# Five-stage network of attention and routed-expert blocks over 1024 tokens

A Trainium2 kernel in raw Bass, and a series of changes to it. Each change is traced through the code, then its result is given.

The kernel keeps the residual `c.x` in SBUF as 8 tiles of 128 tokens by 256 features and sends it through `head_attention`, `causal_block`, `routed_block`, `quantised_attention` and `threshold_block`. Each stage opens blocks in which every engine runs its own instruction stream, and counting semaphores order the streams. Many loops over tiles, pairs or chunks alternate between two or four buffers; `in_pairs` emits the first two trips, and an odd or peeled end, in Python and the rest in a `Fori` loop with a register index. Many matrix products split an operand into a high part made by the scalar engine and a low remainder made by the pool or vector engine, then add three passes from `PASSES` in PSUM. `norm_to_feature_major` turns normalised tiles to feature-major layout through `z` and `ps`, and `add_feature_major` turns a block's output back and adds it.

## The inputs

The reference program's inputs, by name, type and shape:

~~~text
x: float32 [4, 256, 256]
ctx_2048: float32 [4, 256, 256]
L0_xattn_Wq: float32 [256, 256]
L0_xattn_bq: float32 [256]
L0_xattn_Wk: float32 [256, 256]
L0_xattn_bk: float32 [256]
L0_xattn_Wv: float32 [256, 256]
L0_xattn_bv: float32 [256]
L0_xattn_Wo: float32 [256, 256]
L0_xattn_bo: float32 [256]
L0_ffn_positions: int32 [2, 128]
L0_ffn_ln1_w: float32 [256]
L0_ffn_ln2_w: float32 [256]
L0_ffn_q_w: float32 [3072, 256]
L0_ffn_kv_w: float32 [4160, 256]
L0_ffn_o_w: float32 [256, 2048]
L0_ffn_gate_w: float32 [16, 256]
L0_ffn_w1: float32 [16, 352, 256]
L0_ffn_w2: float32 [16, 256, 176]
L0_ffn_sh_gu_w: float32 [704, 256]
L0_ffn_sh_down_w: float32 [256, 352]
L1_xattn_Wq: float32 [256, 256]
L1_xattn_bq: float32 [256]
L1_xattn_Wkv: float32 [256, 512]
L1_xattn_bkv: float32 [512]
L1_xattn_Wp: float32 [256, 256]
L1_xattn_bp: float32 [256]
L1_ffn_gate_weight: float32 [32, 256]
L1_ffn_gate_up_proj: float32 [32, 192, 256]
L1_ffn_down_proj: float32 [32, 256, 96]
~~~

## The kernel

This version passes the check below. Parts that the changes do not touch are left out, as marked.

~~~python
from contextlib import ExitStack
import numpy as np
import concourse.bass as bass
from concourse import mybir
from concourse.alu_op_type import AluOpType as ALU
F32 = mybir.dt.float32
F32R = mybir.dt.float32r
BF16 = mybir.dt.bfloat16
I16 = mybir.dt.int16
ACT = mybir.ActivationFunctionType
AX = mybir.AxisListType
P = 128
B, S, D = 4, 256, 256
T = B * S
NT = T // P
NC = D // P
H, HD = 16, 16
HALF = 512
NHALF = T // HALF
class Counter:
    def __init__(self, engine, sem):
        self.engine, self.sem, self.n = engine, sem, 0
# ... lines 23 to 26 left out
class Core:
# ... lines 28 to 30 left out
    def sb(self, name, shape, dtype=F32, ctx=None):
        return (ctx or self.ctx).enter_context(self.nc.sbuf_tensor(name, shape, dtype))
    def ps(self, name, shape, dtype=F32, ctx=None):
        return (ctx or self.ctx).enter_context(self.nc.psum_tensor(name, shape, dtype))
    def sem(self, name):
        return self.ctx.enter_context(self.nc.semaphore(name))
# ... lines 37 to 42 left out
    def column(self, tensor, t):
        return tensor[:, t:t + 1] if isinstance(t, int) else tensor[:, bass.ds(t, 1)]
def f32(ap):
    return ap.bitcast(F32)
def load_constants(c):
# ... lines 48 to 50 left out
    with nc.Block() as block:
        @block.sync
        def _(sp):
            sp.dma_start(c.x[:], c.dram["x"]).then_inc(loaded, 16)
            sp.dma_start(c.ident[:], c.dram["ident"]).then_inc(loaded, 16)
            sp.dma_start(c.vecs[:], c.dram["vecs"]).then_inc(loaded, 16)
            sp.wait_ge(loaded, 48)
        @block.vector
        def _(dve):
            dve.wait_ge(loaded, 48)
            nc.vector.tensor_copy(c.ident_bf[:], c.ident[:]).then_inc(prepared, 1)
            nc.vector.memset(c.ones[:], 1.0).then_inc(prepared, 1)
            dve.wait_ge(prepared, 2)
def row_statistics(c, name, src, eps=1e-5, second_eps=None):
    nc = c.nc
    stats_done, root_done, own = c.sem(name + "_var"), c.sem(name + "_root"), c.sem(name + "_own")
    with nc.Block() as block:
        @block.vector
        def _(dve):
            step = Counter(dve, own)
            for t in range(NT):
                ins = nc.vector.bn_stats(c.bn[:, t, :], src[:, t, :])
            step.after(ins)
            for t in range(NT):
                ins = nc.vector.bn_aggr(c.mean_var[:, t, :], c.bn[:, t, :])
            step.after(ins)
            step.after(nc.vector.tensor_scalar(c.stat[:, 0, :], c.mean_var[:, :, 1], eps, None, ALU.add))
            inverse_root(c, dve, step, stats_done, root_done, 1, c.stat[:, 0, :], c.rstd[:])
            step.after(nc.vector.scalar_tensor_tensor(out=c.shift[:], in0=c.mean_var[:, :, 0], scalar=-1.0,
                                                      in1=c.rstd[:], op0=ALU.mult, op1=ALU.mult))
            if second_eps is not None:
                step.after(nc.vector.tensor_tensor(c.stat[:, 0, :], c.mean_var[:, :, 1], c.rstd[:], ALU.mult))
                step.after(nc.vector.tensor_tensor(c.stat[:, 0, :], c.stat[:, 0, :], c.rstd[:], ALU.mult))
                step.after(nc.vector.tensor_scalar(c.stat[:, 0, :], c.stat[:, 0, :], second_eps, None, ALU.add))
                inverse_root(c, dve, step, stats_done, root_done, 2, c.stat[:, 0, :], c.rms[:])
        @block.scalar
        def _(act):
            for n in range(1 if second_eps is None else 2):
                act.wait_ge(stats_done, n + 1)
                nc.scalar.activation(c.stat[:, 1, :], c.stat[:, 0, :], ACT.Sqrt).then_inc(root_done, 1)
# ... lines 91 to 101 left out
POOL_HEADS = 5
def head_attention(c):
    nc = c.nc
    row_statistics(c, "ha_norm", c.x)
    with ExitStack() as ctx:
# ... lines 107 to 152 left out
        with nc.Block() as block:
            @block.sync
            def _(sp):
                sp.dma_start(w[:], c.dram["ha_w"]).then_inc(w_loaded, 16)
                sp.dma_start(bias[:], c.dram["ha_bias"]).then_inc(w_loaded, 16)
                def front(t, k):
                    if not (isinstance(t, int) and t < 2):
                        sp.wait_ge(qkv_done, t - 1)
                    sp.dma_start(cT[k][:], c.dram["ctx_tiles"][t]).then_inc(ctx_loaded[k], 16)
                tiles(sp, front, lambda t, k, first: None)
            @block.scalar
            def _(act):
                def front(t, k):
                    nc.scalar.activation(xn[k][:], c.x[:, t, :], ACT.Identity, scale=c.column(c.rstd, t),
                                         bias=c.column(c.shift, t)).then_inc(normed, 1)
                    act.wait_ge(x_turned, t + 1)
                    nc.scalar.activation(xT[k][:].rearrange("p c t -> p (c t)"), psT[:],
# ... lines 170 to 175 left out
                    nc.scalar.activation(vT[k][:].rearrange("p d g -> p g d"),
                                         psKV[:, D:2 * D].rearrange("p (g d) -> p g d", g=H),
                                         ACT.Copy).then_inc(qkv_ready, 1)
                def back(t, k, first):
                    act.wait_ge(sub_done, t + 1)
                    nc.scalar.activation(ex[:], sc[:], ACT.Exp).then_inc(exp_done, 1)
# ... lines 182 to 186 left out
            def _(pe):
                pe.wait_ge(w_loaded, 32)
                def front(t, k):
                    pe.wait_ge(normed, t + 1)
                    pe.wait_ge(xT_ready, t)
                    for n in range(NC):
# ... lines 193 to 205 left out
                def slot_loads(t, k):
                    return (t - k) // 2 * 16 + 16 if isinstance(t, int) else (t - k) * 8 + 16
                def back(t, k, first):
                    pe.wait_ge(at_ready, t + 1)
                    for n in range(NC):
# ... lines 211 to 232 left out
            @block.gpsimd
            def _(pool):
                def back(t, k, first):
                    pool.wait_ge(qkv_ready, t + 1)
                    pool.wait_ge(at_ready, t)
                    products(nc.gpsimd, 0, POOL_HEADS, k, *qk_operands(0, POOL_HEADS, k)).then_inc(qk_pool, 1)
                    pool.wait_ge(prob_ready, t + 1)
                    products(nc.gpsimd, 0, POOL_HEADS, k, *pv_operands(0, POOL_HEADS, k)).then_inc(pv_pool, 1)
                tiles(pool, lambda t, k: None, back)
            @block.vector
            def _(dve):
                def residual(t):
                    nc.vector.tensor_tensor(c.x[:, t, :], c.x[:, t, :], psO[:], ALU.add).then_inc(added, 1)
                def back(t, k, first):
                    steps = 0
                    def after(ins):
# ... lines 249 to 273 left out
                    nc.vector.tensor_reduce(at[k][:], prod[:].rearrange("p h (d g) -> p h d g", d=HD), AX.X,
                                            ALU.add).then_inc(at_ready, 1)
                tiles(dve, lambda t, k: None, back)
                dve.wait_ge(out_done, NT)
                residual(NT - 1)
def causal_block(c):
    nc = c.nc
    row_statistics(c, "cb_norm", c.x, second_eps=1e-6)
    scaled, tile_step = c.sem("cb_scaled"), c.sem("cb_tile_step")
    with nc.Block() as block:
        @block.vector
        def _(dve):
            nc.vector.tensor_tensor(c.scale2[:], c.rstd[:], c.rms[:], ALU.mult).then_inc(scaled, 1)
            nc.vector.tensor_tensor(c.shift2[:], c.shift[:], c.rms[:], ALU.mult).then_inc(scaled, 1)
            dve.wait_ge(scaled, 2)
    def keep_normed(pool, t):
        nc.gpsimd.tensor_scalar(c.hid[:, t, :], c.x[:, t, :], c.column(c.rstd, t), c.column(c.shift, t),
                                ALU.mult, ALU.add).then_inc(tile_step, 1)
    norm_to_feature_major(c, "cb_turn", c.x, c.scale2, c.shift2, gain=0, tile_work=keep_normed)
    causal_attention(c)
    add_feature_major(c, "cb_out", c.out_t, c.hid)
PASSES = ((0, 0), (0, 1), (1, 0))
def in_pairs(engine, n, body, peel_last=False):
    straight = n % 2 or (2 if peel_last else 0)
    body(0, 0)
    body(1, 1)
    with engine.Fori(0, (n - 2 - straight) // 2) as i:
        for j in range(2):
            body(i * 2 + (2 + j), j)
    for t in range(n - straight, n):
        body(t, t % 2)
def loads_of_slot(t, k):
    return ((t - k) // 2 + 1) * 16 if isinstance(t, int) else (t - k) * 8 + 16
def norm_to_feature_major(c, name, src, scale, shift, gain=None, tile_work=None):
    nc = c.nc
    with ExitStack() as ctx:
        z = [c.sb(f"{name}_z{k}", [P, D], ctx=ctx) for k in range(2)]
        ps = [c.ps(f"{name}_ps{k}", [P, NC, P], ctx=ctx) for k in range(2)]
        (normed, turned, hi_done, lo_done), start = c.shared_sems("norm", ("normed", "turned", "hi", "lo"))
        def token(t):
            return slice(t * P, (t + 1) * P) if isinstance(t, int) else bass.ds(t * P, P)
        with nc.Block() as block:
            @block.scalar
            def _(act):
                def split_hi(t, k):
                    act.wait_ge(turned, start + t + 1)
                    for n in range(NC):
                        g = 1.0 if gain is None else c.vecs[:, gain + n:gain + n + 1]
                        ins = nc.scalar.activation(c.fT[0][:, n, token(t)], ps[k][:, n, :], ACT.Copy, scale=g)
                    ins.then_inc(hi_done, 1)
                def body(t, k):
                    nc.scalar.activation(z[k][:], src[:, t, :], ACT.Identity, scale=c.column(scale, t),
                                         bias=0.0 if shift is None else c.column(shift, t)).then_inc(normed, 1)
                    if not (isinstance(t, int) and t == 0):
                        split_hi(t - 1, 1 - k)
                in_pairs(act, NT, body)
                split_hi(NT - 1, 1)
            @block.tensor
            def _(pe):
                def body(t, k):
                    pe.wait_ge(normed, start + t + 1)
                    if not (isinstance(t, int) and t < 2):
                        pe.wait_ge(lo_done, start + t - 1)
                    for n in range(NC):
                        ins = nc.tensor.transpose(ps[k][:, n, :], z[k][:, n * P:(n + 1) * P], c.ident[:])
                    ins.then_inc(turned, 1)
                in_pairs(pe, NT, body)
            @block.vector
            def _(dve):
                def body(t, k):
                    dve.wait_ge(hi_done, start + t + 1)
                    for n in range(NC):
                        hi, lo = f32(c.fT[0][:, n, token(t)]), c.fT[1][:, n, token(t)]
                        if gain is None:
                            ins = nc.vector.tensor_tensor(lo, ps[k][:, n, :], hi, ALU.subtract)
                        else:
                            ins = nc.vector.scalar_tensor_tensor(
                                out=lo, in0=ps[k][:, n, :], scalar=c.vecs[:, gain + n:gain + n + 1], in1=hi,
                                op0=ALU.mult, op1=ALU.subtract)
                    ins.then_inc(lo_done, 1)
                in_pairs(dve, NT, body)
            if tile_work:
                @block.gpsimd
                def _(pool):
                    for t in range(NT):
                        tile_work(pool, t)
def add_feature_major(c, name, acc, dst, extra=None):
    nc = c.nc
    with ExitStack() as ctx:
        ps = [c.ps(f"{name}_ps{k}", [P, D], ctx=ctx) for k in range(4)]
        (turned, added), start = c.shared_sems("add", ("turned", "added"))
        base = c.sem(name + "_base") if extra is not None else None
        with nc.Block() as block:
            @block.tensor
            def _(pe):
                for t in range(NT):
                    if t >= 4:
                        pe.wait_ge(added, start + t - 3)
                    for n in range(NC):
                        ins = nc.tensor.transpose(ps[t % 4][:, n * P:(n + 1) * P], acc[:, n, t * P:(t + 1) * P],
                                                  c.ident[:])
                    ins.then_inc(turned, 1)
            if extra is not None:
                @block.gpsimd
                def _(pool):
                    for t in range(NT):
                        nc.gpsimd.tensor_tensor(dst[:, t, :], dst[:, t, :], extra[:, t, :], ALU.add).then_inc(base, 1)
            @block.vector
            def _(dve):
                for t in range(NT):
                    dve.wait_ge(turned, start + t + 1)
                    if extra is not None:
                        dve.wait_ge(base, t + 1)
                    nc.vector.tensor_tensor(dst[:, t, :], dst[:, t, :], ps[t % 4][:], ALU.add).then_inc(added, 1)
NH, DH, QHD = 16, 128, 192
PAIRS = NH // 2
QSCALE = float(QHD) ** -0.5
def causal_attention(c):
    nc = c.nc
    with ExitStack() as ctx:
# ... lines 394 to 439 left out
        def pairs(engine, body):
            with engine.Fori(0, PAIRS - 1) as p:
                body(p, False)
            body(PAIRS - 1, True)
        with nc.Block() as block:
            @block.sync
            def _(sp):
                sp.dma_start(mask_raw[:], c.dram["mask"]).then_inc(mask_loaded, 16)
                sp.dma_start(raw[:], c.dram["ca_w"][0]).then_inc(qkv_loaded, 16)
                sp.dma_start(raw_o[:], c.dram["ca_wo"][0]).then_inc(wo_loaded, 16)
                with sp.Fori(0, PAIRS - 1) as p:
                    sp.wait_ge(w_lo, p * 4 + 3)
                    sp.dma_start(raw[:], c.dram["ca_w"][p + 1]).then_inc(qkv_loaded, 16)
                    sp.wait_ge(w_lo, p * 4 + 4)
                    sp.dma_start(raw_o[:], c.dram["ca_wo"][p + 1]).then_inc(wo_loaded, 16)
            @block.gpsimd
            def _(pool):
                def split(part, count):
                    pool.wait_ge(w_hi, count)
                    if part == 3:
                        out, a, hi = wo[1][:], raw_o[:], f32(wo[0][:])
                    else:
                        out, a, hi = w[1][:, part], raw[:, part], f32(w[0][:, part])
                    nc.gpsimd.tensor_tensor(out, a, hi, ALU.subtract).then_inc(w_lo, 1)
                for part in range(3):
                    split(part, part + 1)
                def body(p, last):
                    for u in range(8):
                        k = u % 2
                        pool.wait_ge(inv_done, p * 8 + (u + 1))
                        nc.gpsimd.tensor_tensor(e[k][:, 0:P], e[k][:, 0:P], inv[:, k, 0:1].to_broadcast([P, P]),
                                                ALU.mult)
                        nc.gpsimd.tensor_tensor(e[k][:, P:], e[k][:, P:], inv[:, k, 1:2].to_broadcast([P, 2 * P]),
                                                ALU.mult).then_inc(p_done, 1)
                        if u == 0:
                            split(3, p * 4 + 4)
                        elif u < 4 and not last:
                            split(u - 1, p * 4 + (4 + u))
                pairs(pool, body)
            @block.scalar
            def _(act):
                nc.scalar.activation(dummy[:], c.ones[:, 0:1], ACT.Exp).then_inc(exp_done, 1)
                def split(part, p):
                    if part == 3:
                        act.wait_ge(wo_loaded, p * 16 + 16)
                        act.wait_ge(out_done, p * 4)
                        nc.scalar.activation(wo[0][:], raw_o[:], ACT.Copy).then_inc(w_hi, 1)
                    else:
                        act.wait_ge(qkv_loaded, p * 16 + 16)
                        nc.scalar.activation(w[0][:, part], raw[:, part], ACT.Copy).then_inc(w_hi, 1)
# ... lines 490 to 518 left out
                        if s in (8, 9) and not last:
                            for j in (2 * (s - 8), 2 * (s - 8) + 1):
                                evacuate(p + 1, j)
                    if not last:
                        for j in range(4, 12):
                            evacuate(p + 1, j)
                pairs(act, body)
            @block.tensor
            def _(pe):
                def project(p, j):
                    if j >= 4:
                        pe.wait_ge(proj_lo, p * 12 + (j - 3))
                    b, m = bank[j % 4], j // 4
                    if j < 8:
                        h, half = j // 2 % 2, j % 2
                        for n, (x, y) in enumerate(PASSES):
                            for ch in range(NC):
                                ins = nc.tensor.matmul(b[:], w[x][:, m, ch, h * DH:(h + 1) * DH],
                                                       c.fT[y][:, ch, half * HALF:(half + 1) * HALF],
                                                       start=(n + ch == 0), stop=(n == 2 and ch == NC - 1))
                    else:
                        for i in range(2):
                            t = 2 * (j - 8) + i
                            for n, (x, y) in enumerate(PASSES):
                                for ch in range(NC):
                                    ins = nc.tensor.matmul(b[:, i * 2 * DH:(i + 1) * 2 * DH],
                                                           c.fT[y][:, ch, t * P:(t + 1) * P], w[x][:, 2, ch, :],
                                                           start=(n + ch == 0), stop=(n == 2 and ch == NC - 1))
                    ins.then_inc(proj_done, 1)
# ... lines 548 to 577 left out
                def output(p, last):
                    pe.wait_ge(oT_lo, p * 4 + 4)
                    pe.wait_ge(w_lo, p * 4 + 4)
                    for j in range(4):
                        if last:
                            pe.wait_ge(out_added, PAIRS * 4 - 4)
                        else:
                            pe.wait_ge(proj_lo, p * 12 + (24 - 3 + j))
                        ch, half = j // 2, j % 2
                        for n, (x, y) in enumerate(PASSES):
                            for h in range(2):
                                ins = nc.tensor.matmul(bank[j][:], wo[x][:, h, ch * P:(ch + 1) * P],
                                                       oT[y][:, h, half * HALF:(half + 1) * HALF],
                                                       start=(n + h == 0), stop=(n == 2 and h == 1))
                        ins.then_inc(out_done, 1)
                pe.wait_ge(mask_ready, 2)
                pe.wait_ge(w_lo, 3)
                for j in range(12):
                    project(0, j)
                def body(p, last):
                    pe.wait_ge(proj_lo, p * 12 + 8)
                    for s in range(11):
                        if s < 8:
                            scores(p, s)
                        if s == 3:
                            pe.wait_ge(proj_lo, p * 12 + 12)
                        if s >= 3:
                            weigh(p, s - 3)
                        if 1 <= s < 9:
                            turn(p, s - 1)
                        if s in (8, 9) and not last:
                            if s == 8:
                                pe.wait_ge(w_lo, p * 4 + 7)
                            pe.wait_ge(out_added, p * 4)
                            for j in (2 * (s - 8), 2 * (s - 8) + 1):
                                project(p + 1, j)
                    if not last:
                        for j in range(4, 12):
                            project(p + 1, j)
                    output(p, last)
                pairs(pe, body)
            @block.vector
            def _(dve):
                nc.vector.memset(c.out_t[:], 0.0).then_inc(mask_ready, 1)
                dve.wait_ge(mask_loaded, 16)
                nc.vector.tensor_copy(mask[:], mask_raw[:]).then_inc(mask_ready, 1)
                dve.wait_ge(mask_ready, 2)
                def evacuate(p, j):
                    dve.wait_ge(proj_hi, p * 12 + (j + 1))
                    hi, scale = projected(j, 0)
# ... lines 628 to 636 left out
                def body(p, last):
                    for s in range(12):
                        if 1 <= s < 9:
                            k = (s - 1) % 2
                            dve.wait_ge(exp_done, p * 8 + (s + 1))
                            nc.vector.reciprocal(inv[:, k, :], total[:, k, :]).then_inc(inv_done, 1)
                        if 2 <= s < 10:
                            k = (s - 2) % 2
# ... lines 645 to 647 left out
                        if s < 8:
# ... lines 649 to 651 left out
                            nc.vector.tensor_reduce(top[:, k, 1:2], ps_s[k][:, P:], AX.X, ALU.max,
                                                    negate=True).then_inc(top_done, 1)
                        if s >= 5 and s % 2 == 1:
                            b = (s - 5) // 2
# ... lines 656 to 665 left out
                    for j in range(4):
                        ch, half = j // 2, j % 2
                        dst = c.out_t[:, ch, half * HALF:(half + 1) * HALF]
                        dve.wait_ge(out_done, p * 4 + (j + 1))
                        dve.wait_ge(out_added, p * 4)
                        nc.vector.tensor_tensor(dst, dst, bank[j][:], ALU.add).then_inc(out_added, 1)
                pairs(dve, body)
ROWS = 32
WCOLS = 2 * NC * P + D + P
def top_k_mask(c, dve, step, probs, top, mask, n_experts):
# ... lines 676 to 679 left out
    step.after(nc.vector.tensor_tensor(mask[:], mask[:], probs[:], ALU.not_equal))
def route(c, name, n_experts, top_k, threshold=None, shared=False):
    nc = c.nc
    width = n_experts + 8
    with ExitStack() as ctx:
# ... lines 685 to 702 left out
        with nc.Block() as block:
            @block.sync
            def _(sp):
                sp.dma_start(gate[:], c.dram[name + "_gate"]).then_inc(loaded, 16)
            @block.scalar
            def _(act):
                act.wait_ge(loaded, 16)
                nc.scalar.activation(g[0][:], gate[:], ACT.Copy).then_inc(g_hi, 1)
                act.wait_ge(shifted, 1)
                nc.scalar.activation(experts, experts, ACT.Exp).then_inc(exped, 1)
                for k in range(NHALF):
                    act.wait_ge(turned, k + 1)
                    nc.scalar.activation(c.route_t[0:ROWS, k * HALF:(k + 1) * HALF], ps_w[k][:],
                                         ACT.Copy).then_inc(hi_done, 1)
            @block.tensor
            def _(pe):
                pe.wait_ge(g_lo, 1)
                for t in range(NT):
                    for n, (x, y) in enumerate(PASSES):
                        for ch in range(NC):
                            ins = nc.tensor.matmul(ps_l[:, t, :], c.fT[x][:, ch, t * P:(t + 1) * P], g[y][:, ch, :],
                                                   start=(n + ch == 0), stop=(n == 2 and ch == NC - 1))
                ins.then_inc(logits, 1)
                pe.wait_ge(weighted, 1)
                for t in range(NT):
                    k, c0 = t // 4, t % 4 * P
                    ins = nc.tensor.matmul(ps_w[k][:, c0:c0 + P], weights[:, t, :], c.ident[:], start=True, stop=True)
                    if t % 4 == 3:
                        ins.then_inc(turned, 1)
            @block.vector
            def _(dve):
# ... lines 734 to 773 left out
                for k in range(NHALF):
                    dve.wait_ge(hi_done, k + 1)
                    cols = slice(k * HALF, (k + 1) * HALF)
                    nc.vector.tensor_tensor(c.route_t[ROWS:2 * ROWS, cols], ps_w[k][:],
                                            f32(c.route_t[0:ROWS, cols]), ALU.subtract).then_inc(lo_done, 1)
def experts(c, name, n_chunks):
    nc = c.nc
    with ExitStack() as ctx:
# ... lines 782 to 812 left out
        with nc.Block() as block:
            @block.sync
            def _(sp):
                def load(ck, k):
                    if not (isinstance(ck, int) and ck < 2):
                        sp.wait_ge(w_lo, ck - 1)
                    sp.dma_start(raw[k][:], c.dram[name + "_w"][ck]).then_inc(loaded[k], 16)
                in_pairs(sp, n_chunks, load)
            @block.gpsimd
            def _(pool):
                def split(ck, k):
                    pool.wait_ge(w_hi, ck + 1)
                    nc.gpsimd.tensor_tensor(w[k][1][:], raw[k][:], f32(w[k][0][:]), ALU.subtract).then_inc(w_lo, 1)
                in_pairs(pool, n_chunks, split)
            @block.scalar
            def _(act):
                def split(ck, k):
                    act.wait_ge(loaded[k], loads_of_slot(ck, k))
                    if not (isinstance(ck, int) and ck < 2):
                        act.wait_ge(down_done, ck * 2 - 2)
                    nc.scalar.activation(w[k][0][:], raw[k][:], ACT.Copy).then_inc(w_hi, 1)
# ... lines 834 to 836 left out
                def body(ck, k):
                    for h in range(2):
                        n = ck * 2 + h
                        if not zero(n):
                            take_hi(n - 1, 1 - h)
                        act.wait_ge(gate_done, n + 1)
                        nc.scalar.activation(gated[h][:], ps_g[h][:], ACT.Silu).then_inc(silu_done, 1)
                    if not (isinstance(ck, int) and ck == n_chunks - 1):
                        split(ck + 1, 1 - k)
                split(0, 0)
                in_pairs(act, n_chunks, body, peel_last=True)
                take_hi(2 * n_chunks - 1, 1)
                act.wait_ge(down_done, 2 * n_chunks)
                for ch in range(NC):
                    for h in range(NHALF):
                        nc.scalar.activation(c.out_t[:, ch, h * HALF:(h + 1) * HALF], acc[ch][h][:],
                                             ACT.Copy).then_inc(taken, 1)
            @block.tensor
            def _(pe):
                def down_products(n, h, k):
# ... lines 857 to 862 left out
                def body(ck, k):
                    pe.wait_ge(w_lo, ck + 1)
                    for h in range(2):
                        n = ck * 2 + h
                        cols = slice(h * HALF, (h + 1) * HALF)
                        for i, (x, y) in enumerate(PASSES):
                            for ch in range(NC):
                                ins = nc.tensor.matmul(ps_g[h][:], w[k][x][:, gate_up(0, ch)], c.fT[y][:, ch, cols],
                                                       start=(i + ch == 0), stop=(i == 2 and ch == NC - 1))
                        ins.then_inc(gate_done, 1)
                        pe.wait_ge(routed_done, n)
                        nc.tensor.matmul(ps_r[:], w[k][0][0:2 * ROWS, select], c.route_t[:, cols], start=True,
                                         stop=True).then_inc(route_done, 1)
                        pe.wait_ge(inner_done, n)
                        for i, (x, y) in enumerate(PASSES):
                            for ch in range(NC):
                                ins = nc.tensor.matmul(ps_u[:], w[k][x][:, gate_up(1, ch)], c.fT[y][:, ch, cols],
                                                       start=(i + ch == 0), stop=(i == 2 and ch == NC - 1))
                        ins.then_inc(up_done, 1)
                        if not zero(n):
                            down_products(n - 1, 1 - h, k if h == 1 else 1 - k)
# ... lines 884 to 896 left out
                def body(ck, k):
                    for h in range(2):
                        n = ck * 2 + h
                        if not zero(n):
                            take_lo(n - 1, 1 - h)
                        dve.wait_ge(silu_done, n + 1)
                        dve.wait_ge(route_done, n + 1)
                        if not zero(n):
                            dve.wait_ge(inner_done, n)
                        nc.vector.tensor_tensor(routed[h][:], ps_r[:], gated[h][:], ALU.mult).then_inc(routed_done, 1)
                        dve.wait_ge(up_done, n + 1)
                        dve.wait_ge(routed_done, n + 1)
                        if not zero(n):
                            dve.wait_ge(a_lo, n - 1)
                        nc.vector.tensor_tensor(inner[h][:], ps_u[:], routed[h][:], ALU.mult).then_inc(inner_done, 1)
# ... lines 912 to 920 left out
            def _(dve):
                step = Counter(dve, own)
                step.after(nc.vector.tensor_tensor(sq[:], c.hid[:], c.hid[:], ALU.mult))
                step.after(nc.vector.tensor_reduce(c.stat[:, 0, :], sq[:], AX.X, ALU.add))
                step.after(nc.vector.tensor_scalar(c.stat[:, 0, :], c.stat[:, 0, :], 1.0 / D, 1e-6, ALU.mult, ALU.add))
                inverse_root(c, dve, step, squared, root, 1, c.stat[:, 0, :], c.rms[:])
            @block.scalar
            def _(act):
                act.wait_ge(squared, 1)
                nc.scalar.activation(c.stat[:, 1, :], c.stat[:, 0, :], ACT.Sqrt).then_inc(root, 1)
# ... lines 931 to 934 left out
SLOT = 4 * HD
LN255 = float(np.log(255.0))
NPAIR = H // 2
# ... lines 938 to 953 left out
def quantise(c, a):
    nc = c.nc
    with ExitStack() as ctx:
# ... lines 957 to 975 left out
        with nc.Block() as block:
            @block.tensor
            def _(pe):
                for g, (kind, n) in enumerate(groups):
                    if g >= 4:
                        pe.wait_ge(by_act if g % 2 else by_dve, (g - 4) // 2 + 1)
                    for t in range(NT):
                        ins = nc.tensor.transpose(slots[g % 4][:, t * P:(t + 1) * P], source(kind, n, t),
                                                  c.ident_bf[:])
                    ins.then_inc(turned, 1)
            @block.scalar
            def _(act):
                for g in range(1, len(groups), 2):
                    act.wait_ge(turned, g + 1)
                    nc.scalar.activation(target(*groups[g]), slot(g), ACT.Copy).then_inc(by_act, 1)
            @block.vector
            def _(dve):
                for g in range(0, len(groups), 2):
                    dve.wait_ge(turned, g + 1)
                    nc.vector.tensor_copy(target(*groups[g]), slot(g)).then_inc(by_dve, 1)
def project_in(c, a, ctx, q_rows, k_rows, v_cols):
# ... lines 997 to 1018 left out
    with nc.Block() as block:
        @block.sync
        def _(sp):
            sp.dma_start(w_raw[:], c.dram["qa_w"]).then_inc(loaded, 16)
            sp.dma_start(ctx_raw[:], c.dram["ctx_t"]).then_inc(loaded, 16)
            sp.dma_start(bias[:], c.dram["qa_bias"]).then_inc(loaded, 16)
        @block.gpsimd
        def _(pool):
            pool.wait_ge(hi_done, 2)
            nc.gpsimd.tensor_tensor(w[1][:], w_raw[:, :, 0:3 * D], f32(w[0][:]), ALU.subtract).then_inc(lo_done, 1)
            nc.gpsimd.tensor_tensor(a.wp[1][:], w_raw[:, :, 3 * D:], f32(a.wp[0][:]), ALU.subtract).then_inc(lo_done, 1)
            pool.wait_ge(hi_done, 3)
            nc.gpsimd.tensor_tensor(cT[1][:], ctx_raw[:], f32(cT[0][:]), ALU.subtract).then_inc(lo_done, 1)
        @block.scalar
        def _(act):
            act.wait_ge(loaded, 48)
            nc.scalar.activation(w[0][:], w_raw[:, :, 0:3 * D], ACT.Copy).then_inc(hi_done, 1)
            nc.scalar.activation(a.wp[0][:], w_raw[:, :, 3 * D:], ACT.Copy).then_inc(hi_done, 1)
            nc.scalar.activation(cT[0][:], ctx_raw[:], ACT.Copy).then_inc(hi_done, 1)
            for j in range(8):
                act.wait_ge(done, j + 1)
                dst = (qf, kf)[j // 4][:, (j % 4) * 2 * H:(j % 4 + 1) * 2 * H, :]
                nc.scalar.activation(dst.rearrange("p h d -> p (h d)"), bank[j][:], ACT.Copy).then_inc(out, 1)
            for j in range(4):
                act.wait_ge(done, j + 9)
                ch, half = j // 2, j % 2
                nc.scalar.activation(vf[:, ch, half * HALF:(half + 1) * HALF], bank[j][:], ACT.Identity,
                                     bias=c.vecs[:, 4 + ch:5 + ch]).then_inc(out, 1)
        @block.tensor
        def _(pe):
            pe.wait_ge(lo_done, 1)
            for m in range(2):
                if m == 1:
                    pe.wait_ge(lo_done, 3)
                src = (c.fT, cT)[m]
                for t in range(NT):
# ... lines 1055 to 1108 left out
def attend(c, a):
    nc = c.nc
    LAG_T, LAG_V = 2, 3
    with ExitStack() as ctx:
# ... lines 1113 to 1143 left out
        with nc.Block() as block:
            @block.gpsimd
            def _(pool):
                def body(t, first):
                    pool.wait_ge(s_done, t * H)
                    nc.gpsimd.tensor_copy(q_now[:], a.q_parts[:, :, tokens(t)]).then_inc(q_ready, 1)
                tiles(pool, body)
            @block.tensor
            def _(pe):
# ... lines 1153 to 1167 left out
                def weigh(t, h):
                    pe.wait_ge(out_act if h % 2 else out_dve, t * (H // 2) + (h // 2 + 1))
                    if h == 0:
                        pe.wait_ge(at_done, t)
# ... lines 1172 to 1183 left out
                def lagging(t, s, lag, work):
                    if s >= lag:
                        work(t, s - lag)
                    elif not (isinstance(t, int) and t == 0):
                        work(t - 1, H + s - lag)
                def body(t, first):
                    pe.wait_ge(q_ready, t + 1)
                    for h in range(H):
                        scores(t, h)
                        lagging(t, h, LAG_T, turn)
                        lagging(t, h, LAG_V, weigh)
                        if h == 5 and not first:
                            turn_output(t - 1)
# ... lines 1197 to 1203 left out
            def _(dve):
                def finish(t):
                    dve.wait_ge(pv_done, t + 1)
                    nc.vector.reciprocal(inv[:], total[:, t, :]).then_inc(inv_done, 1)
                    dve.wait_ge(inv_done, t + 1)
                    nc.vector.tensor_tensor(at[:], ps_o[:], inv[:].unsqueeze(2).to_broadcast([P, H, HD]),
# ... lines 1210 to 1221 left out
                def body(t, first):
                    for h in range(H):
                        dve.wait_ge(s_done, t * H + (h + 1))
                        nc.vector.tensor_reduce(top[:, h % 4:h % 4 + 1], ps_s[h % 2][:], AX.X, ALU.max,
                                                negate=True).then_inc(top_done, 1)
                        if not (first and h < 2) and h % 2 == 0:
                            if h >= 2:
                                take(t, h - 2)
                            else:
                                take(t - 1, H - 2)
                        dve.wait_ge(top_done, t * H + (h + 1))
                        nc.vector.tensor_scalar(shift[:, h % 4:h % 4 + 1], top[:, h % 4:h % 4 + 1],
                                                a.sq[:, t, h:h + 1], LN255, ALU.mult, ALU.add).then_inc(shift_done, 1)
                        if h == 3 and not first:
                            finish(t - 1)
                        if h == 7 and not first:
                            split_lo(t - 1)
                tiles(dve, body)
                take(NT - 1, H - 2)
                finish(NT - 1)
                split_lo(NT - 1)
            @block.scalar
            def _(act):
# ... lines 1245 to 1248 left out
                def split_hi(t):
# ... lines 1250 to 1253 left out
                    ins.then_inc(a_hi, 1)
                def body(t, first):
                    for h in range(H):
                        if h % 2 == 1:
                            if h >= 2:
                                take(t, h - 2)
                            elif not first:
                                take(t - 1, H - 1)
                        act.wait_ge(shift_done, t * H + (h + 1))
                        nc.scalar.activation(e[h % 4][:], ps_s[h % 2][:], ACT.Exp, bias=shift[:, h % 4:h % 4 + 1],
                                             scale=a.sq[:, t, h:h + 1],
                                             accum_out=total[:, t, h:h + 1]).then_inc(exp_done, 1)
                        if h == 6 and not first:
                            split_hi(t - 1)
# ... lines 1268 to 1277 left out
            def _(pe):
                for j in range(4):
                    out_ch, half = j // 2, j % 2
                    for n, (x, y) in enumerate(PASSES):
                        for ch in range(NC):
                            ins = nc.tensor.matmul(bank[j][:], a.wp[x][:, ch, out_ch * P:(out_ch + 1) * P],
                                                   a.aT[y][:, ch, half * HALF:(half + 1) * HALF],
                                                   start=(n + ch == 0), stop=(n == 2 and ch == NC - 1))
                    ins.then_inc(done, 1)
            @block.scalar
            def _(act):
                for j in range(4):
                    out_ch, half = j // 2, j % 2
                    act.wait_ge(done, j + 1)
                    nc.scalar.activation(c.out_t[:, out_ch, half * HALF:(half + 1) * HALF], bank[j][:],
                                         ACT.Identity, bias=c.vecs[:, 6 + out_ch:7 + out_ch]).then_inc(out, 1)
L0_CHUNKS = (18 * 176 + P - 1) // P
L1_CHUNKS = 32 * 96 // P
def threshold_block(c):
    row_statistics(c, "tb_norm", c.x)
    norm_to_feature_major(c, "tb_turn", c.x, c.rstd, c.shift)
    route(c, "tb_route", 32, 8, threshold=0.8)
    experts(c, "tb_moe", L1_CHUNKS)
    add_feature_major(c, "tb_out", c.out_t, c.x)
def build(nc, dram, out):
    with ExitStack() as ctx:
        c = Core(nc, ctx, dram)
        c.x = c.sb("x_res", [P, NT, D])
        c.ident = c.sb("ident_sb", [P, P])
        c.ident_bf = c.sb("ident_bf", [P, P], BF16)
        c.ones = c.sb("ones", [P, P])
        c.vecs = c.sb("vecs_sb", [P, 16])
        c.bn = c.sb("bn", [P, NT, 6])
        c.mean_var = c.sb("mean_var", [P, NT, 2])
# ... lines 1312 to 1314 left out
        c.rms = c.sb("rms", [P, NT])
        c.out_t = c.sb("out_t", [P, NC, T])
        c.fT = [c.sb(f"fT{x}", [P, NC, T], F32R) for x in range(2)]
        c.hid = c.sb("hid", [P, NT, D])
        c.route_t = c.sb("route_t", [2 * ROWS, T], F32R)
        c.scale2 = c.sb("scale2", [P, NT])
        c.shift2 = c.sb("shift2", [P, NT])
        load_constants(c)
        head_attention(c)
        causal_block(c)
        routed_block(c)
        quantised_attention(c)
        threshold_block(c)
        store(c, out)
def store(c, out):
    nc = c.nc
    stored = c.sem("stored")
    with nc.Block() as block:
        @block.sync
        def _(sp):
            sp.dma_start(out, c.x[:]).then_inc(stored, 16)
            sp.wait_ge(stored, 16)
def chunks(gate, up, down, sizes, n_chunks):
    rows = n_chunks * P
    pad = lambda m: np.concatenate([m, np.zeros((rows - len(m), D), np.float32)])
# ... lines 1340 to 1381 left out
def kernel(**inputs):
# ... lines 1383 to 1386 left out
    dram = {n: nc.dram_tensor("in_" + n, v.shape, mybir.dt.from_np(v.dtype), kind="ExternalInput").ap()
            for n, v in arrays.items()}
    out = nc.dram_tensor("out", (P, NT, D), F32, kind="ExternalOutput").ap()
# ... lines 1390 to 1394 left out
~~~

## The check

Each version is built for the chip and then run in the instruction-level simulator with its race detector on. The run must end, and the outputs must be finite and agree with the reference within bounds. A version can fail by a data race (a PSUM bank conflict among them), a semaphore race, a deadlock, NaN or inf, wrong values, a read of memory that it has not written, or a refusal by the build. The simulator fills memory that was never written with NaN and refuses most reads of bytes that still belong to an earlier tile.

## Change 1, to the kernel above

This one passes the check and is taken as given; a later change starts from it.

~~~diff
--- before.py
+++ after.py
@@ -286,7 +286,7 @@
             nc.vector.tensor_tensor(c.scale2[:], c.rstd[:], c.rms[:], ALU.mult).then_inc(scaled, 1)
             nc.vector.tensor_tensor(c.shift2[:], c.shift[:], c.rms[:], ALU.mult).then_inc(scaled, 1)
             dve.wait_ge(scaled, 2)
-    def keep_normed(pool, t):
+    def keep_normed(pool, t, k):
         nc.gpsimd.tensor_scalar(c.hid[:, t, :], c.x[:, t, :], c.column(c.rstd, t), c.column(c.shift, t),
                                 ALU.mult, ALU.add).then_inc(tile_step, 1)
     norm_to_feature_major(c, "cb_turn", c.x, c.scale2, c.shift2, gain=0, tile_work=keep_normed)
@@ -355,20 +355,18 @@
             if tile_work:
                 @block.gpsimd
                 def _(pool):
-                    for t in range(NT):
-                        tile_work(pool, t)
+                    in_pairs(pool, NT, lambda t, k: tile_work(pool, t, k))
 def add_feature_major(c, name, acc, dst, extra=None):
     nc = c.nc
     with ExitStack() as ctx:
         ps = [c.ps(f"{name}_ps{k}", [P, D], ctx=ctx) for k in range(4)]
-        (turned, added), start = c.shared_sems("add", ("turned", "added"))
-        base = c.sem(name + "_base") if extra is not None else None
+        turned, added, base = c.sem(name + "_turned"), c.sem(name + "_added"), c.sem(name + "_base")
         with nc.Block() as block:
             @block.tensor
             def _(pe):
                 for t in range(NT):
                     if t >= 4:
-                        pe.wait_ge(added, start + t - 3)
+                        pe.wait_ge(added, t - 3)
                     for n in range(NC):
                         ins = nc.tensor.transpose(ps[t % 4][:, n * P:(n + 1) * P], acc[:, n, t * P:(t + 1) * P],
                                                   c.ident[:])
@@ -381,7 +379,7 @@
             @block.vector
             def _(dve):
                 for t in range(NT):
-                    dve.wait_ge(turned, start + t + 1)
+                    dve.wait_ge(turned, t + 1)
                     if extra is not None:
                         dve.wait_ge(base, t + 1)
                     nc.vector.tensor_tensor(dst[:, t, :], dst[:, t, :], ps[t % 4][:], ALU.add).then_inc(added, 1)
@@ -467,9 +465,8 @@
                     for u in range(8):
                         k = u % 2
                         pool.wait_ge(inv_done, p * 8 + (u + 1))
-                        nc.gpsimd.tensor_tensor(e[k][:, 0:P], e[k][:, 0:P], inv[:, k, 0:1].to_broadcast([P, P]),
-                                                ALU.mult)
-                        nc.gpsimd.tensor_tensor(e[k][:, P:], e[k][:, P:], inv[:, k, 1:2].to_broadcast([P, 2 * P]),
+                        nc.gpsimd.tensor_scalar(e[k][:, 0:P], e[k][:, 0:P], inv[:, k, 0:1], 1.0, ALU.mult, ALU.mult)
+                        nc.gpsimd.tensor_scalar(e[k][:, P:], e[k][:, P:], inv[:, k, 1:2], 1.0, ALU.mult,
                                                 ALU.mult).then_inc(p_done, 1)
                         if u == 0:
                             split(3, p * 4 + 4)
@@ -1299,7 +1296,7 @@
     route(c, "tb_route", 32, 8, threshold=0.8)
     experts(c, "tb_moe", L1_CHUNKS)
     add_feature_major(c, "tb_out", c.out_t, c.x)
-def build(nc, dram, out):
+def build(nc, dram, out, upto=99):
     with ExitStack() as ctx:
         c = Core(nc, ctx, dram)
         c.x = c.sb("x_res", [P, NT, D])
@@ -1321,9 +1318,18 @@
         c.shift2 = c.sb("shift2", [P, NT])
         load_constants(c)
         head_attention(c)
+        if upto == 0:
+            return store(c, out)
         causal_block(c)
+        if upto == 1:
+            c.x = c.hid
+            return store(c, out)
         routed_block(c)
+        if upto == 2:
+            return store(c, out)
         quantised_attention(c)
+        if upto == 3:
+            return store(c, out)
         threshold_block(c)
         store(c, out)
 def store(c, out):
~~~

## Change 2, on top of change 1

~~~diff
--- before.py
+++ after.py
@@ -360,13 +360,14 @@
     nc = c.nc
     with ExitStack() as ctx:
         ps = [c.ps(f"{name}_ps{k}", [P, D], ctx=ctx) for k in range(4)]
-        turned, added, base = c.sem(name + "_turned"), c.sem(name + "_added"), c.sem(name + "_base")
+        (turned, added), start = c.shared_sems("add", ("turned", "added"))
+        base = c.sem(name + "_base") if extra is not None else None
         with nc.Block() as block:
             @block.tensor
             def _(pe):
                 for t in range(NT):
                     if t >= 4:
-                        pe.wait_ge(added, t - 3)
+                        pe.wait_ge(added, start + t - 3)
                     for n in range(NC):
                         ins = nc.tensor.transpose(ps[t % 4][:, n * P:(n + 1) * P], acc[:, n, t * P:(t + 1) * P],
                                                   c.ident[:])
@@ -379,7 +380,7 @@
             @block.vector
             def _(dve):
                 for t in range(NT):
-                    dve.wait_ge(turned, t + 1)
+                    dve.wait_ge(turned, start + t + 1)
                     if extra is not None:
                         dve.wait_ge(base, t + 1)
                     nc.vector.tensor_tensor(dst[:, t, :], dst[:, t, :], ps[t % 4][:], ALU.add).then_inc(added, 1)
~~~

This change makes `add_feature_major` take `turned` and `added` from `c.shared_sems`, adds `start` to its waits, and creates `base` only when `extra` is given. Two things are to be checked: whether `start` equals the count that both `turned` and `added` hold when each call begins, and whether every use of `base` lies on a path where `extra` is not None.

The tensor engine ends each of its 8 trips with `ins.then_inc(turned, 1)`, and the vector engine ends each of its 8 adds with `.then_inc(added, 1)`. Both semaphores rise by 8 per call, so they stand level between calls and one `start` can serve both. The edited lines are letter for letter those of the printed kernel, which passes with this same `c.shared_sems("add", ("turned", "added"))`. Counted from `start`, the add of tile t waits for t + 1 transposed tiles. The transposes of tile t, from t = 4, wait for t - 3 adds, and these include tile t - 4, the last reader of `ps[t % 4]`.

`base` is None when `extra` is None. Its two uses are `.then_inc(base, 1)` in the gpsimd block and `dve.wait_ge(base, t + 1)` in the vector loop, and each stands under `if extra is not None:`. With `extra`, 8 increments meet thresholds 1 to 8 on a semaphore made for that call. Without it, neither line is emitted, so None is never used.

Verdict: it passes the check.

Result: the version passed the check.

## Change 3, on top of change 2

~~~diff
--- before.py
+++ after.py
@@ -523,10 +523,13 @@
                 pairs(act, body)
             @block.tensor
             def _(pe):
-                def project(p, j):
+                def project(p, j, first=False):
                     if j >= 4:
                         pe.wait_ge(proj_lo, p * 12 + (j - 3))
-                    b, m = bank[j % 4], j // 4
+                    elif not first:
+                        pe.wait_ge(out_added, p * 4 + (j + 1 - 8))
+                    b = bank[j % 4]
+                    m, n = (j // 4, 0) if j < 8 else (2, 0)
                     if j < 8:
                         h, half = j // 2 % 2, j % 2
                         for n, (x, y) in enumerate(PASSES):
@@ -591,7 +594,7 @@
                 pe.wait_ge(mask_ready, 2)
                 pe.wait_ge(w_lo, 3)
                 for j in range(12):
-                    project(0, j)
+                    project(0, j, True)
                 def body(p, last):
                     pe.wait_ge(proj_lo, p * 12 + 8)
                     for s in range(11):
@@ -606,13 +609,15 @@
                         if s in (8, 9) and not last:
                             if s == 8:
                                 pe.wait_ge(w_lo, p * 4 + 7)
-                            pe.wait_ge(out_added, p * 4)
                             for j in (2 * (s - 8), 2 * (s - 8) + 1):
-                                project(p + 1, j)
+                                project_next(p, j)
                     if not last:
                         for j in range(4, 12):
                             project(p + 1, j)
                     output(p, last)
+                def project_next(p, j):
+                    pe.wait_ge(out_added, p * 4)
+                    project(p + 1, j, True)
                 pairs(pe, body)
             @block.vector
             def _(dve):
~~~

This change gives `project` a `first` flag with an `out_added` wait for `j < 4`, rewrites how `m` is chosen, and moves the next pair's first projections into `project_next`. Two things are to be checked: whether each projection into `bank[j]` for `j < 4` still follows the vector engine's last read of that bank, and whether `project_next` is bound before `body` runs and `m` keeps its values.

Calls with `j < 4` come from `project(0, j, True)` and from `project(p + 1, j, True)` in `project_next`. Both pass True, so the wait under `elif not first:` is never emitted. `project_next` first issues `pe.wait_ge(out_added, p * 4)`. The vector engine raises `out_added` by 1 with each of four `nc.vector.tensor_tensor(dst, dst, bank[j][:], ALU.add)` per pair, so p * 4 means that every add through pair p - 1 has finished. Those adds are the last reads of the banks, because `output` of pair p - 1 is issued after projections 4 to 11 of pair p. In trip 0 the threshold is 0; the banks then last held projections 8 to 11 of pair 0, covered by `pe.wait_ge(proj_lo, p * 12 + 12)` at `s == 3`. The wait now appears once per projection with an unchanged threshold, so the order is kept.

`project_next` is defined before `pairs(pe, body)`, the line that calls `body`, so the name is bound. `m` is 0 or 1 for `j < 8` and 2 for 8 to 11, which equals `j // 4`. The `n` set beside it is overwritten by `enumerate(PASSES)` before any use.

Verdict: it passes the check.

Result: the version passed the check.

## Change 4, on top of change 2

~~~diff
--- before.py
+++ after.py
@@ -842,7 +842,7 @@
                     if not (isinstance(ck, int) and ck == n_chunks - 1):
                         split(ck + 1, 1 - k)
                 split(0, 0)
-                in_pairs(act, n_chunks, body, peel_last=True)
+                in_pairs(act, n_chunks, body)
                 take_hi(2 * n_chunks - 1, 1)
                 act.wait_ge(down_done, 2 * n_chunks)
                 for ch in range(NC):
~~~

This change lets the scalar engine's `body` in `experts` run under `in_pairs` without `peel_last`, which alters how the final chunks are emitted when `n_chunks` is even. Two things are to be checked: whether `w_hi` rises once per chunk, in step with the pool engine's `split`, and whether the guard `ck == n_chunks - 1` still takes effect at the last chunk for each value of `n_chunks`.

`threshold_block` calls `experts` with `L1_CHUNKS` = 32 * 96 // 128 = 24. On the scalar engine `split(0, 0)` raises `w_hi` once, and each `body(ck, k)` then calls `split(ck + 1, 1 - k)`. Bodies 0 to 22 bring the count to 24, which meets the pool engine's highest wait, `pool.wait_ge(w_hi, ck + 1)` at ck = 23. Through chunk 23 the two streams are in step.

The guard needs `isinstance(ck, int)`. With n = 24 and no `peel_last`, `straight` is 0: bodies 0 and 1 get Python integers, and the `Fori` loop of 11 trips covers 2 to 23 with a register expression. At chunk 23 the guard is not an int test that can succeed, so `split(24, 0)` is emitted. For `L0_CHUNKS` = 25, `straight` is 1 and chunk 24 stays an integer.

`split(24, 0)` waits for `loaded[0]` to reach 24 * 8 + 16 = 208. Only the sync engine's `load` raises it, by 16 for each of the 12 even chunks, which ends at 192. The scalar engine waits forever, its `take_hi(2 * n_chunks - 1, 1)` is never reached, and the block cannot close.

Verdict: it deadlocks.

Result: the version deadlocked.

~~~text
DeadlockException: Deadlock detected!
simulate(): machine quiescent with 18 timeline(s) still parked — deadlock:
  The program has branches, so an instruction said to be still to come may never run.
  Core 0: ACT is stuck at I-6627 (FusedRegOps, just before kernel.py:831): tb_moe_loaded0 (Sem229) is 192 and must be >= 208. Everything found on this core that adds to it has run; SP I-5940 (DMACopy, kernel.py:817) is the last in program order.
  Core 0: SP is stuck at I-6399 (EventSemaphore): barrier_Pool_Activation_PE_DVE_SP_release (Sem97) is 0 and must be >= 1. PL I-6402 (EventSemaphore) would add 4, but comes 1 instruction after I-6401, where P
~~~

## Change 5, on top of change 2

~~~diff
--- before.py
+++ after.py
@@ -286,7 +286,7 @@
             nc.vector.tensor_tensor(c.scale2[:], c.rstd[:], c.rms[:], ALU.mult).then_inc(scaled, 1)
             nc.vector.tensor_tensor(c.shift2[:], c.shift[:], c.rms[:], ALU.mult).then_inc(scaled, 1)
             dve.wait_ge(scaled, 2)
-    def keep_normed(pool, t, k):
+    def keep_normed(pool, t):
         nc.gpsimd.tensor_scalar(c.hid[:, t, :], c.x[:, t, :], c.column(c.rstd, t), c.column(c.shift, t),
                                 ALU.mult, ALU.add).then_inc(tile_step, 1)
     norm_to_feature_major(c, "cb_turn", c.x, c.scale2, c.shift2, gain=0, tile_work=keep_normed)
@@ -355,7 +355,8 @@
             if tile_work:
                 @block.gpsimd
                 def _(pool):
-                    in_pairs(pool, NT, lambda t, k: tile_work(pool, t, k))
+                    for t in range(NT):
+                        tile_work(pool, t)
 def add_feature_major(c, name, acc, dst, extra=None):
     nc = c.nc
     with ExitStack() as ctx:
@@ -466,8 +467,9 @@
                     for u in range(8):
                         k = u % 2
                         pool.wait_ge(inv_done, p * 8 + (u + 1))
-                        nc.gpsimd.tensor_scalar(e[k][:, 0:P], e[k][:, 0:P], inv[:, k, 0:1], 1.0, ALU.mult, ALU.mult)
-                        nc.gpsimd.tensor_scalar(e[k][:, P:], e[k][:, P:], inv[:, k, 1:2], 1.0, ALU.mult,
+                        nc.gpsimd.tensor_tensor(e[k][:, 0:P], e[k][:, 0:P], inv[:, k, 0:1].to_broadcast([P, P]),
+                                                ALU.mult)
+                        nc.gpsimd.tensor_tensor(e[k][:, P:], e[k][:, P:], inv[:, k, 1:2].to_broadcast([P, 2 * P]),
                                                 ALU.mult).then_inc(p_done, 1)
                         if u == 0:
                             split(3, p * 4 + 4)
@@ -1230,7 +1232,7 @@
                         dve.wait_ge(top_done, t * H + (h + 1))
                         nc.vector.tensor_scalar(shift[:, h % 4:h % 4 + 1], top[:, h % 4:h % 4 + 1],
                                                 a.sq[:, t, h:h + 1], LN255, ALU.mult, ALU.add).then_inc(shift_done, 1)
-                        if h == 3 and not first:
+                        if h == 4 and not first:
                             finish(t - 1)
                         if h == 7 and not first:
                             split_lo(t - 1)
~~~

This change restores the plain `keep_normed` loop and the broadcast `tensor_tensor` scaling of `e[k]`, and moves `finish(t - 1)` in `attend` from `h == 3` to `h == 4`. Two things are to be checked: whether the broadcast multiplies cover all of `e[k]` before `p_done` rises, and whether the vector engine can reach `finish(t - 1)` without any `s_done` increment issued after `weigh(t, 0)` waits on `at_done`.

The two multiplies cover `e[k][:, 0:P]` with `inv[:, k, 0:1]` and `e[k][:, P:]` with `inv[:, k, 1:2]` broadcast over 2 * P columns. Only the second carries `p_done`. The Trainium skill's GPSIMD page says that an instruction completes when all eight cores are done, and its TensorE page says that each core is strictly first-in first-out, so both halves are scaled when `p_done` rises.

In `attend`, the tensor engine at h = 3 issues `scores(t, 3)`, `turn(t, 1)`, then `weigh(t, 0)`, because `LAG_V` is 3. That call holds on `pe.wait_ge(at_done, t)`, and `scores(t, 4)` comes after it on the same engine. `finish(t - 1)` on the vector engine produces `at[:]` for the previous tile, and it now follows `dve.wait_ge(s_done, t * H + (h + 1))` with h = 4.

Take t = 1. The vector engine needs `s_done` at 16 + 5 = 21, while the tensor engine has issued 16 + 4 = 20 score heads. Head 4 waits behind `at_done`, `at_done` waits for `finish(0)`, and `finish(0)` waits for head 4. The circle is closed, and nothing moves.

Verdict: it deadlocks.

Result: the version deadlocked.

~~~text
DeadlockException: Deadlock detected!
simulate(): machine quiescent with 23 timeline(s) still parked — deadlock:
  core 0 I-4419: parked on DeviceAcquire { device: Engine { engine: PE, component: WAIT_STAGE }, role: OTHER, parts: DeviceParts { mask: 65535, mode: 0 } }
  core 0 I-4419: parked on SemWait { wait: SyncWait { sync_type: semaphore, id: 209, ant_name: Some("qa_at_done"), wait_mode: sem_ge_reg, wait_value: None, wait_reg: Some("PE_tmp_4314") }, receive_overhead_ns: 29 }
  core 0 I-4420: parked on DeviceAcquire { device: Engine { engine: PE, component: WAIT_STAGE }, role: OTHER, parts: DeviceParts { mask: 65535, mode: 0 } }
  core 0 I-4421: parked on DeviceAcquire { device: Engine { engine: PE, component: WAIT_STAGE }, role: OTHER, parts: DeviceParts { mask: 65535, mode: 0 } }
[cut]
~~~
